# A change to a kernel

A Trainium2 kernel in raw Bass. Each change is traced through the code before it is run; then its result is given, and at the end why.

## The inputs

From the reference program:

~~~python
kernel_name = 'mk_audio_tower_d1_tok_aud1d512_r4_b42581'
~~~

The reference program's inputs, by name, type and shape:

~~~text
x: float32 [32, 120000]
L0_attn_nu: float32 [128]
L0_attn_theta: float32 [128]
L0_attn_gamma_real: float32 [128]
L0_attn_gamma_imag: float32 [128]
L0_ffn_Wr: float32 [128, 8]
L0_ffn_W1: float32 [8, 128, 512]
L0_ffn_b1: float32 [8, 512]
L0_ffn_W2: float32 [8, 512, 128]
L0_ffn_b2: float32 [8, 128]
~~~

## The kernel

This version passes the check below. Parts that the changes do not touch are left out, as marked.

~~~python
from contextlib import ExitStack
import numpy as np
import concourse.bass as bass
from concourse import mybir
ALU = mybir.AluOpType
ACT = mybir.ActivationFunctionType
AX = mybir.AxisListType
F32 = mybir.dt.float32
F16 = mybir.dt.float16
I32 = mybir.dt.int32
U16 = mybir.dt.uint16
P = 128
D = 128
# ... lines 14 to 17 left out
L = 120
# ... lines 19 to 23 left out
E, F, CAP = 8, 512, 1024
FC = F // P
GROUPS = ((0, 32), (32, 64), (64, 128))
# ... lines 27 to 41 left out
WOVEN = 2
# ... lines 43 to 46 left out
LAG = L - 1 + P
# ... lines 48 to 57 left out
def constants():
# ... lines 59 to 61 left out
    basis = (scale * np.cos(np.pi * (2.0 * t + 1.0) * k / (2.0 * D))).astype(np.float32)
# ... lines 63 to 65 left out
    block = np.arange(2 * P).reshape(2, P).T
    base = (block // CHUNKS) * FRAMES + (block % CHUNKS) * L
    unit = np.append(4.0 ** np.arange(ROUNDS - 1, -1, -1), 0.0)
# ... lines 69 to 77 stand in the diff
        "first_of_expert": (p[:, None] == np.arange(E)[None, :]),
        "slot_numbers": p[:, None] + P * np.arange(SLOT_TILES)[None, :],
# ... lines 80 to 84 left out
    table, at = [], {}
    n = 0
    for name, a in parts.items():
        a = np.ascontiguousarray(a, np.float32) if a.dtype != np.float32 else a
        at[name] = (n, n + a.shape[1])
        n += a.shape[1]
        table.append(a)
    return np.concatenate(table, axis=1), at
def half_constants():
# ... lines 94 to 97 left out
    parts = {
# ... lines 99 to 101 left out
        "ones": np.ones((P, P)),
# ... lines 103 to 105 left out
    at, n = {}, 0
    for name, a in parts.items():
        at[name] = (n, n + a.shape[1])
        n += a.shape[1]
    return np.concatenate([a.astype(np.float16) for a in parts.values()], axis=1), at
class Steps:
    def __init__(self, eng):
        self.eng, self.n, self.base = eng, 0, 0
    def one(self):
        self.n += 1
        return 1
    def all(self):
        return self.base + self.n
    def loop(self, start, end, per, peel=False):
        at = self.n
        first = start
        if peel:
            yield start
            assert self.n == at + per, (self.n - at, per)
            first = start + 1
        with self.eng.Fori(first, end) as i:
            self.base, self.n = i * per + (at - start * per), 0
            yield i
            assert self.n == per, (self.n, per)
        self.base, self.n = 0, at + (end - start) * per
# ... lines 131 to 136 left out
def due(value):
    return not isinstance(value, int) or value > 0
def build(nc, x, nu, theta, gamma_r, gamma_i, Wr, W1, b1, W2, b2, out):
    table, at = constants()
    const_dram = nc.inline_tensor(table, name="constants").ap()
# ... lines 142 to 145 left out
    answers = nc.dram_tensor("answers", [2, WEAVES, P * WOVEN], F32).ap()
# ... lines 147 to 152 stand in the diff
            return ctx.enter_context(nc.sbuf_tensor(name, shape, dt))
        const = sb("const", [P, NC1])
        cut = {n: const[:, a:b] for n, (a, b) in at.items()}
        wr_c = sb("wr_c", [P, E])
        mu = sb("mu", [P, 3, 3])
        mu_parts = sb("mu_parts", [P, 4])
# ... lines 159 to 167 left out
        woven = ring_all[:, :, :, :].rearrange("p a b c -> p (a b c)")[:, 0:(LAG + 2 * P) * WOVEN].rearrange(
# ... lines 169 to 175 left out
        wr_place = sb("wr_place", [P, 4, 4, E])
# ... lines 177 to 180 left out
        setup = sb("setup", [P, 6, L + P])
        behind = setup[:, :, :].rearrange("p a b -> p (a b)")[:, 6 * (L + P) - 2 * 20 * HB:]
        pairs_of = behind[:, 0:2 * 9 * HB].rearrange("p (r n) -> p r n", r=2)
        fours_of = behind[:, 2 * 9 * HB:2 * 20 * HB].rearrange("p (r n) -> p r n", r=2)
        par = sb("par", [P, 6])
# ... lines 186 to 189 left out
        w2_ring = sb("w2_ring", [P, 2, FC, D])
# ... lines 191 to 196 stand in the diff
                "xin": [xin_all[:, :, :, :].rearrange("p a b c -> p (a b c)"), 0],
                "setup": [setup[:, :, :].rearrange("p a b -> p (a b)"), 0]}
# ... lines 199 to 223 left out
        half_const = take("setup", half_table.shape[1] // 2).bitcast(F16)
# ... lines 225 to 238 left out
        scores, parts, weight = (take("setup", E * SLOT_TILES).rearrange("p (e m) -> p e m", m=SLOT_TILES)
# ... lines 240 to 249 left out
        banks = ctx.enter_context(nc.psum_tensor("banks", [P, 8, 512], F32))
# ... lines 251 to 253 left out
            return 4 + c % 4
# ... lines 255 to 260 stand in the diff
        rate_ready = sem("rate_ready")
        decay_ready = sem("decay_ready")
        reduced_ready = sem("reduced_ready")
        trig_ready = sem("trig_ready")
        tables_ready = sem("tables_ready")
# ... lines 266 to 268 left out
        wr_sum = sem("wr_sum")
        wr_ready = sem("wr_ready")
        kernel_ready = sem("kernel_ready")
        shift_ready = sem("shift_ready")
        woven_ready = sem("woven_ready")
        powers_ready = sem("powers_ready")
        dve_own = sem("dve_own")
# ... lines 276 to 289 left out
        mu_ready = sem("mu_ready")
        powers_of_mu = sem("powers_of_mu")
# ... lines 292 to 299 left out
        placed = sem("placed")
# ... lines 301 to 357 left out
        R_, ANG, RED, SIN, COS, Q = (setup[:, n, 0:NT] for n in range(6))
        KPAD = setup[:, 0, 0:L - 1 + P]
# ... lines 360 to 366 stand in the diff
                windows = bass.AP(woven.tensor, woven.offset + (SHIFTS - 1 - first) * WOVEN,
                                  [[WOVEN * step, WEAVES], [-WOVEN, PIECE], [1, REACH * WOVEN]])
                sp.dma_start(bass.AP(toeplitz.tensor, first * WEAVES * REACH * WOVEN,
                                     [[REACH * WOVEN, WEAVES], [WEAVES * REACH * WOVEN, PIECE], [1, REACH * WOVEN]]),
                             windows).then_inc(toeplitz_out, 16)
            def state_answers():
                sp.dma_start(bass.AP(answers.tensor, 0, [[P * WOVEN, WEAVES], [WEAVES * P * WOVEN, 2], [1, P * WOVEN]]),
                             bass.AP(woven.tensor, woven.offset + LAG * WOVEN,
                                     [[WOVEN * step, WEAVES], [P * WOVEN, 2], [1, P * WOVEN]])).then_inc(toeplitz_out, 16)
            def weights(e, slot):
                sp.dma_start(w1_ring[:, slot], bass.AP(W1.tensor, e * (D * F) + slot * D * F,
                                                       [[F, D], [1, F]])).then_inc(weights_in[slot], 16)
                sp.dma_start(w2_ring[:, slot], bass.AP(W2.tensor, e * (D * F) + slot * D * F,
                                                       [[D, P], [P * D, FC], [1, D]])).then_inc(weights_in[slot], 16)
            def load_pairs(slot, h, c, pairs=L // 2):
                for q in range(2):
                    sp.dma_start(xin[q * (L // 2):q * (L // 2) + pairs, slot],
                                 frame_pairs(h, c, q, pairs)).then_inc(x_in[slot], 16)
# ... lines 385 to 390 stand in the diff
                        if c == 4:
                            sp.wait_ge(woven_ready, WOVEN + 1)
# ... lines 393 to 396 left out
                else:
                    with sp.Fori(1, CHUNKS // 2 - 1) as cc:
                        for slot in range(2):
                            sp.wait_ge(xt_ready, 8 * cc + (4 * slot + 32 * h - 4))
                            load_pairs(slot, h, 2 * cc + slot)
                sp.wait_ge(xt_ready, 32 * h + 20)
# ... lines 403 to 406 left out
                sp.wait_ge(xt_ready, 32 * h + 24)
# ... lines 408 to 411 left out
                sp.dma_start(xin[last_pair, 1, :, 0:D + TAIL], tail).then_inc(x_in[1], 16)
                sp.dma_start(xin[last_pair, 1, :, D + TAIL:2 * D],
                             zeros_dram.rearrange("(a b) c -> a b c", a=2)).then_inc(x_in[1], 16)
                if h == 0:
                    sp.wait_ge(toeplitz_out, 16 * 7)
                def fill(i, slot, whole=False):
                    if due(8 * i + (2 * slot + 32 * h - 6)):
                        sp.wait_ge(y_ready, 8 * i + (2 * slot + 32 * h - 6))
                    sp.dma_start(ring[L:L + 2, slot].rearrange("p k t -> p (k t)"), bass.AP(
                        answers.tensor, i * (TURN * P) + slot * RING * P,
                        [[D * P, 2], [1, RING * P]])).then_inc(ring_in[slot], 16)
                    for first in range(0, L, SHIFTS):
                        zeros = 0 if whole else first
                        sp.dma_start(lags[first:first + SHIFTS, slot, :, zeros:L, :].rearrange("p g t w -> p g (t w)"), bass.AP(
                            toeplitz.tensor,
                            i * (TURN * REACH) + (slot * RING * REACH + (L - SHIFTS - first + zeros) * WOVEN),
# ... lines 428 to 431 left out
                def move_ends(g):
                    first, end = GROUPS[g]
                    sp.wait_ge(e_copied, 8 * h + end // 16)
                    for ri in range(2):
                        sp.dma_start(e2[first:end, ri, HB:COLS],
                                     ends[ri:97 + ri:32, first // 16:end // 16, :, 0:COLS - HB]).then_inc(e_moved[g], 16)
                def move_states(g):
                    first, end = GROUPS[g]
                    sp.wait_ge(s_ready, 2 * (3 * h + g + 1))
                    for ri in range(2):
                        sp.dma_start(xn[L + ri:L + ri + 1, first:end, :], s2[first:end, ri, :]).then_inc(s_moved[g], 16)
# ... lines 443 to 450 left out
                with sp.Fori(2, D // TURN) as i:
# ... lines 452 to 456 left out
                else:
                    sp.dma_start(b2_all[:, :, :].rearrange("p e d -> p (e d)"),
                                 bass.AP(b2.tensor, 0, [[0, P], [1, E * D]])).then_inc(vectors_in, 16)
                    sp.dma_start(wr_all[:, :, :].rearrange("p d e -> p (d e)"),
                                 bass.AP(Wr.tensor, 0, [[0, P], [1, E * D]])).then_inc(vectors_in, 16)
                    sp.dma_start(b1_rows[:, :], b1.rearrange("e (f p) -> (e f) p", p=P)).then_inc(vectors_in, 16)
                    sp.dma_start(half_const, half_dram).then_inc(vectors_in, 16)
                    for slot in range(2):
                        weights(0, slot)
                sp.wait_ge(y_added, 32 * (h + 1))
                def store_rows(c):
                    rows = LAST if c == CHUNKS - 1 else L
                    sp.dma_start(out_rows(h, c, rows), hid[0:rows, HB * c:HB * (c + 1), :]).then_inc(rows_out[c // 4], 16)
                for c in range(CHUNKS):
                    store_rows(c)
            sp.wait_ge(far_ready, 1)
            for h in range(2):
                sp.dma_start(bass.AP(away_dram.tensor, h * HB * PADDED, [[PADDED, HB], [ROWS * PADDED, E], [1, PADDED]]),
                             far[:, h * PADDED:(h + 1) * PADDED]).then_inc(far_out, 16)
            sp.wait_ge(far_out, 32)
            for part in range(2):
                sp.dma_start(gone[:, part:TB:2, :],
                             bass.AP(away_dram.tensor, part * P * L, [[L, P], [ROWS * PADDED, E], [1, L]])
                             ).then_inc(gone_in, 16)
            with sp.Fori(1, E // 2) as i:
                for slot in range(2):
                    sp.wait_ge(down_ready, i * 4 + (2 * slot - 2))
# ... lines 484 to 501 stand in the diff
                if due(it - 1):
                    act.wait_ge(scales_turned, it - 1)
                act.activation(wide[:, c % 2], small[:, c % 2, 4, :].unsqueeze(2).broadcast_to([L, HB, E]),
                               ACT.Copy).then_inc(wide_ready, 1)
            for h in range(2):
                def copy_xt(n, G):
                    act.wait_ge(xt_ready, G + 1)
                    if due(G - 1):
                        act.wait_ge(h_ready, G - 1)
                    act.activation(xt[:, n % 2], banks[:, n % 2, 0:4 * L].rearrange("p (a b) -> p a b", a=4),
                                   ACT.Copy).then_inc(xt_copied, 1)
                def copy_h(n, slot, G, cc):
                    act.wait_ge(h_ready, G + 1)
# ... lines 515 to 517 left out
                def normalise(c, slot, first, last):
                    if first == DVE_TILES:
                        act.wait_ge(nb_ready, c + (CHUNKS * h + 1))
                    for b in range(first, last):
# ... lines 522 to 527 left out
                def chunk(cc, slot, first=False, last=False):
                    G0 = 8 * cc + (4 * slot + 32 * h)
                    for n in range(4):
                        if not (last and n == 3):
                            copy_xt(n + 1, G0 + (n + 1))
# ... lines 533 to 538 stand in the diff
                    act.wait_ge(l_part, 4 * CHUNKS)
                copy_xt(0, 32 * h)
                if h:
                    act.wait_ge(rows_out[0], 64)
                chunk(0, 0, first=True)
                chunk(0, 1, last=h == 0)
                if h == 0:
                    act.wait_ge(woven_ready, 2)
                    for w in range(1, WOVEN):
                        act.wait_ge(shift_ready, w)
                        act.activation(woven[0:P - w, :, w], banks[0:P - w, 6 + w % 2, 0:LAG + 2 * P],
                                       ACT.Copy).then_inc(woven_ready, 1)
# ... lines 551 to 573 left out
                for c in range(CHUNKS):
                    for n in range(4):
                        G = 4 * c + n + 32 * h
                        act.wait_ge(t2_ready, G + 1)
                        if due(G - 1):
                            act.wait_ge(l_part, G - 1)
# ... lines 580 to 598 left out
            for phase, source in enumerate((upper, lower)):
                for i in turns(act, 0, ROUNDS // 2):
                    for k in range(2):
# ... lines 602 to 604 left out
                        act.wait_ge(sign_ready, 2 * i + (ROUNDS * phase + k + 1))
                        act.activation(counts[:, 2:3], sc[:, 7:8], ACT.Identity, scale=0.5, bias=sc[:, 6:7]
# ... lines 607 to 612 stand in the diff
            act.activation(sc[:, 7:8], sc[:, 7:8], ACT.Gelu)
# ... lines 614 to 644 left out
                    act.activation(parts[:, e:e + 2, :], scores[:, e:e + 2, :], ACT.Exp).then_inc(weight_ready, 2)
# ... lines 646 to 654 stand in the diff
                pe.wait_ge(raw_copied, it + 1)
                pe.transpose(banks[:, logit_bank(c), P:P + L],
                             wide[:, c % 2, :, :].rearrange("p b e -> p (b e)"),
                             cut["identity"][0:L, 0:L]).then_inc(scales_turned, 1)
            for h in range(2):
                def turn(n, G, cc, x1):
# ... lines 661 to 664 left out
                    if due(G - 1):
                        pe.wait_ge(xt_copied, G - 1)
                    spread_rows = banks[:, n % 2, 0:4 * L].rearrange("p (a q j f) -> p a f q j", a=2, q=2, f=2)
                    for i in range(4):
                        a, f = i // 2, i % 2
                        mm = pe.transpose(spread_rows[:, a, f], xin[:, n // 4, 2 * (n % 4) + a, f * D:(f + 1) * D],
# ... lines 671 to 676 stand in the diff
                    if h and n == 2:
                        pe.wait_ge(far_copied, CHUNKS - 2)
                    for i in range(4):
                        mm = pe.matmul(banks[0:L, 2 + n % 4, i * D:(i + 1) * D], xt[:, n % 2, i, :],
                                       cut["basis_t"], start=True, stop=True)
# ... lines 682 to 693 left out
                def shift(w):
                    if w > 2:
                        pe.wait_ge(woven_ready, w)
                    pe.matmul(banks[0:P - w, 6 + w % 2, 0:LAG], cut["identity"][:, w:P], KPAD, start=True, stop=True)
                    pe.matmul(banks[0:P - w, 6 + w % 2, LAG:LAG + 2 * P], cut["identity"][:, w:P],
# ... lines 699 to 704 stand in the diff
                else:
                    eight(0, 160 + 32, last_scales=True)
# ... lines 707 to 712 stand in the diff
                        pe.transpose(banks[0:L, 6 + n, 0:D], src[:, L + 1:NT],
                                     cut["identity"]).then_inc(turned_tables, 1)
# ... lines 715 to 721 left out
                for r in range(8):
                    if r >= 4 or due(8 * h):
                        pe.wait_ge(e_copied, 8 * h + max(r - 3, 0))
                    first, end = next(group for group in GROUPS if 16 * r < group[1])
                    for i in range(4):
                        for j in range(4):
                            k = first + (end - first) // 4 * j + 4 * (r - first // 16) + i
# ... lines 729 to 750 left out
                def turn2(n, c):
# ... lines 752 to 754 left out
                    for j in range(4):
                        mm = pe.transpose(banks[:, n % 2, j * L:(j + 1) * L], hid[:, c * HB + 4 * j + n, :],
                                          cut["identity"][0:L, 0:L])
# ... lines 758 to 768 left out
                pe.wait_ge(placed, 4)
# ... lines 770 to 786 left out
            pe.matmul(banks[:, 1, 0:P], cut["group"], peaks, start=True, stop=True).then_inc(peak_spread, 1)
            pe.wait_ge(vectors_in, 64)
            pe.transpose(banks[:, 2, 0:E * FC], b1_rows[:, :],
                         cut["identity"][0:E * FC, 0:E * FC]).then_inc(b1_turned, 1)
            pe.wait_ge(sum_ready, 1)
            pe.matmul(banks[:, 3, 0:1], cut["group"], sc[:, 4:5], start=True, stop=True).then_inc(sum_spread, 1)
# ... lines 793 to 798 left out
            pe.matmul(banks[:, 5, 0:E], cut["ones"], spread_in[:, 0, :], start=True, stop=True).then_inc(spread_done, 1)
            def offsets(pair):
# ... lines 801 to 807 left out
                pe.matmul(into[:, 8:10], half["ones"], last[:, 1, 0], start=False, stop=True).then_inc(offsets_ready, 1)
# ... lines 809 to 830 left out
            def ffn_turn(n):
                if n < 2 * E:
# ... lines 833 to 835 left out
                    for m in range(4):
                        mm = pe.transpose(banks[:, 0, m * P:(m + 1) * P], normed[:, n // 2 % 2, 4 * (n % 2) + m, :],
                                          cut["identity"])
# ... lines 839 to 861 left out
            for pair in range(PAIRS):
                offsets(pair)
                if pair == 0:
                    pe.wait_ge(spread_in_ready, 2)
                    pe.matmul(banks[:, 5, 2 * E:4 * E], cut["ones"],
# ... lines 867 to 887 left out
            down(2 * E - 1)
        @block.vector
        def _(dve):
            own = Steps(dve)
            dve.memset(banks[0:98, 6:8, :], 0.0)
# ... lines 893 to 909 stand in the diff
                dve.tensor_scalar(Q, ANG, float(1 / TWO_PI), quarter, ALU.mult, ALU.add).then_inc(dve_own, own.one())
                dve.wait_ge(dve_own, own.all())
                dve.tensor_scalar(Q, Q, MAGIC, -MAGIC, ALU.add, ALU.add).then_inc(dve_own, own.one())
                src = ANG
                for part in (C1, C2, C3):
                    dve.wait_ge(dve_own, own.all())
                    dve.scalar_tensor_tensor(dst, Q, -part, src, ALU.mult, ALU.add).then_inc(dve_own, own.one())
                    src = dst
                if n:
                    dve.wait_ge(dve_own, own.all())
# ... lines 920 to 953 stand in the diff
                                       hid[:, bass.ds(c * HB + b, 1), :].rearrange("p a k -> p (a k)"))
                if n == 3:
                    ins.then_inc(dve_own, own.one())
            def moments(slots, ready, with_mean):
# ... lines 958 to 960 left out
                dve.tensor_tensor(diff, mean0, mean1, ALU.subtract).then_inc(dve_own, own.one())
                dve.scalar_tensor_tensor(total, sq0, D * EPS, sq1, ALU.add, ALU.add).then_inc(dve_own, own.one())
                if with_mean:
                    dve.tensor_tensor(mean_sum, mean0, mean1, ALU.add).then_inc(dve_own, own.one())
# ... lines 965 to 968 left out
                dve.tensor_tensor(var, diff, total, ALU.add).then_inc(ready, slots.stop - slots.start)
            def scaled(h, c):
                it = c + CHUNKS * h
                dve.wait_ge(scales_turned, it + 1)
# ... lines 973 to 978 stand in the diff
                        ins = dve.tensor_scalar(xn[0:L, :, bass.ds(c * HB + b, 1)].rearrange("p k a -> p (k a)"),
                                                hid[:, bass.ds(c * HB + b, 1), :].rearrange("p a k -> p (a k)"),
                                                small[:, slot, 4, b:b + 1], small[:, slot, 6, b:b + 1],
                                                ALU.mult, ALU.add)
# ... lines 983 to 987 left out
                def front(cc, slot, first=False, last=False):
                    c = 2 * cc + slot
                    it = c + CHUNKS * h
                    for n in range(4):
                        dve.wait_ge(h_copied, 4 * it + (n + 1))
                        halves_stats(c, slot, n)
                        if n == 1 and not first:
                            bias(c - 1, 1 - slot)
                        if n == 1 and first and h:
                            scaled(0, CHUNKS - 1)
                        if n == 1 and not first:
# ... lines 999 to 1005 left out
                    if not (first or last):
                        dve.wait_ge(nb_ready, c + CHUNKS * h)
                        normalise(c - 1, 1 - slot)
# ... lines 1009 to 1015 stand in the diff
                front(CHUNKS // 2 - 1, 0)
                front(CHUNKS // 2 - 1, 1, last=True)
                bias(CHUNKS - 1, 1)
                def doubled(part, level, far_back, near, dst, done, count):
                    dve.scalar_tensor_tensor(dst, far_back, mu[part, level, 0:1], near,
                                             ALU.mult, ALU.add).then_inc(dve_own, own.one())
                    dve.wait_ge(dve_own, own.all())
                    for ri in range(2):
                        m = (2, 1)[ri]
                        dve.scalar_tensor_tensor(dst[:, ri], far_back[:, 1 - ri], mu[part, level, m:m + 1], dst[:, ri],
                                                 ALU.mult, ALU.add).then_inc(done, count())
# ... lines 1027 to 1041 left out
                def add_products(i):
                    for n in range(8):
                        dve.wait_ge(y_ready, 8 * i + (n + 32 * h + 1))
                        rows = hid[:, :, bass.ds(i * TURN + 4 * n, 4)]
                        dve.tensor_tensor(rows, rows, banks[0:L, 2 + n % 4, :].rearrange("p (k n) -> p n k", k=4),
                                          ALU.add).then_inc(y_added, 1)
                if h == 0:
                    dve.wait_ge(powers_of_mu, 10)
                    dve.wait_ge(woven_ready, WOVEN + 1)
# ... lines 1051 to 1065 left out
                def rows_moments(first, end):
                    if due(end - 2 + CHUNKS * h):
                        dve.wait_ge(rstd2_ready, end - 2 + CHUNKS * h)
                    moments(slice(first % 2, first % 2 + end - first), var2_ready, False)
# ... lines 1070 to 1094 left out
            dve.tensor_tensor(sc[:, 0:1], sc[:, 0:1], sc[:, 8:9], ALU.max).then_inc(dve_own, own.one())
            dve.wait_ge(dve_own, own.all())
# ... lines 1097 to 1102 stand in the diff
            dve.wait_ge(dve_own, own.all())
            dve.tensor_reduce(sc[:, 1:2], peaks_of_expert, AX.X, ALU.max).then_inc(dve_own, own.one())
            dve.wait_ge(dve_own, own.all())
            dve.tensor_scalar(far, far, -1.0, sc[:, 1:2], ALU.mult, ALU.add).then_inc(far_ready, 1)
# ... lines 1107 to 1109 left out
            for phase, source in enumerate((upper, lower)):
                for i in own.loop(0, ROUNDS // 2, 8):
                    for k in range(2):
# ... lines 1113 to 1117 left out
                        dve.scalar_tensor_tensor(marks[1], source, trial[:, k, 1:2], marks[0], ALU.is_lt, ALU.add,
                                                 accum_out=sc[:, 12:13]).then_inc(dve_own, own.one())
                        dve.wait_ge(dve_own, own.all())
                        dve.tensor_scalar(sc[:, 13:14], sc[:, 12:13], PACK_ROUND, -PACK_ROUND,
                                          ALU.add, ALU.add).then_inc(dve_own, own.one())
                        dve.wait_ge(dve_own, own.all())
                        dve.tensor_scalar(counts[:, 0:1], sc[:, 13:14], 1.0 / PACK, None, ALU.mult)
                        dve.tensor_tensor(counts[:, 1:2], sc[:, 12:13], sc[:, 13:14], ALU.subtract
                                          ).then_inc(count_ready, 1)
                        dve.wait_ge(count_spread, turn - phase)
                        dve.scalar_tensor_tensor(passed[:, :], banks[:, 4, 0:3], wanted_below,
                                                 cut["units"][:, bass.ds(i * 6 + 3 * k, 3)], ALU.is_lt, ALU.mult,
                                                 accum_out=delta).then_inc(dve_own, own.one())
                        dve.wait_ge(dve_own, own.all())
                        dve.tensor_scalar(trial[:, 1 - k, :], cut["trials"][:, bass.ds(i * 8 + 4 * (k + 1), 4)],
                                          trial[:, k, 3:4], delta, ALU.add, ALU.add).then_inc(trials_ready, 1)
                dve.wait_ge(trials_ready, (ROUNDS + 1) * (phase + 1))
                dve.tensor_copy(sc[:, 15:16].bitcast(U16)[:, 1 - phase:2 - phase], prefix).then_inc(dve_own, own.one())
                if phase == 0:
# ... lines 1137 to 1141 left out
                    dve.tensor_copy(trial[:, 0, :], cut["trials"][:, 0:4]).then_inc(dve_own, own.one())
# ... lines 1143 to 1147 left out
            dve.tensor_scalar(spread_in[:, 0, :], cut["first_of_expert"], sc[:, 15:16], None, ALU.mult
# ... lines 1149 to 1156 left out
            def extract(pair):
# ... lines 1158 to 1165 left out
                dve.tensor_tensor_scan(flat(numbered[:, pair]), keep[:, :, :].rearrange("p a b -> p (a b)"),
                                       flat(marked_off[:, pair]), 0.0, ALU.mult, ALU.add).then_inc(totals_ready, 1)
# ... lines 1168 to 1191 left out
                for c in range(4):
                    room, start = (bounds[:, n, 4 * pair + c:4 * pair + c + 1] for n in range(2))
                    dve.tensor_scalar(numbered[:, pair, 1, c], numbered[:, pair, 1, c], room, start,
                                      ALU.min, ALU.add).then_inc(dve_own, own.one())
# ... lines 1196 to 1204 left out
            def choose(e):
                for q in range(2):
# ... lines 1207 to 1214 left out
                    dve.tensor_reduce(place[:, 0, :], marked[:, :, :], AX.X, ALU.add).then_inc(dve_own, own.one())
                    dve.scalar_tensor_tensor(place[:, 1, :], base2[:, :, 0], float(P), base2[:, :, 1],
                                             ALU.mult, ALU.add).then_inc(dve_own, own.one())
                    dve.wait_ge(dve_own, own.all())
                    dve.tensor_tensor(index[:, e * SLOT_TILES + 4 * q:e * SLOT_TILES + 4 * q + 4], place[:, 0, :],
                                      place[:, 1, :], ALU.add).then_inc(index_ready, 1)
            def prepare(e):
# ... lines 1222 to 1232 left out
                dve.tensor_tensor(diff, mean0, mean1, ALU.subtract).then_inc(dve_own, own.one())
                dve.tensor_tensor(total, sq0, sq1, ALU.add).then_inc(dve_own, own.one())
                dve.tensor_tensor(mean_sum, mean0, mean1, ALU.add).then_inc(dve_own, own.one())
# ... lines 1236 to 1239 left out
                dve.scalar_tensor_tensor(total, diff, D / 4.0, total, ALU.mult, ALU.add).then_inc(dve_own, own.one())
                dve.wait_ge(dve_own, own.all())
                dve.tensor_scalar(diff, total, 1.0 / D, EPS, ALU.mult, ALU.add).then_inc(dve_own, own.one())
# ... lines 1243 to 1246 left out
                for _ in range(3):
# ... lines 1248 to 1252 left out
                    dve.scalar_tensor_tensor(rstd, square, 1.5, rstd, ALU.add, ALU.mult).then_inc(dve_own, own.one())
                dve.wait_ge(dve_own, own.all())
                dve.scalar_tensor_tensor(shift, mean, -1.0, rstd, ALU.mult, ALU.mult).then_inc(rstd3_ready, 1)
                for m in range(SLOT_TILES):
                    ins = dve.scalar_tensor_tensor(adds[:, e * SLOT_TILES + m, :], found[:, e * SLOT_TILES + m, :],
                                                   mean[:, m:m + 1], wr_all[:, :, e], ALU.subtract, ALU.mult,
# ... lines 1259 to 1263 left out
                dve.tensor_tensor(score, score, spread[:, 0, e:e + 1].broadcast_to([P, SLOT_TILES]),
                                  ALU.subtract).then_inc(score_ready, 1)
            def collect(e):
                for g in range(2):
                    dve.wait_ge(down_ready, 2 * e + g + 1)
                    dve.tensor_tensor(adds[:, e * SLOT_TILES + 4 * g:e * SLOT_TILES + 4 * g + 4, :],
                                      banks[:, 5 + g, :].rearrange("p (m d) -> p m d", m=4),
                                      b2_all[:, e:e + 1, :].broadcast_to([P, 4, D]), ALU.add).then_inc(down_copied, 1)
            def weigh(e, g):
                if g == 0:
                    dve.wait_ge(weight_ready, e + 1)
                    dve.tensor_tensor(weight[:, e, :], parts[:, e, :],
                                      spread[:, 1, e:e + 1].broadcast_to([P, SLOT_TILES]), ALU.mult).then_inc(dve_own, own.one())
# ... lines 1277 to 1279 left out
                dve.tensor_tensor(dst, dst, weight[:, e, 4 * g:4 * g + 4].unsqueeze(2).broadcast_to([P, 4, D]),
# ... lines 1281 to 1308 left out
        @block.gpsimd
# ... lines 1310 to 1329 stand in the diff
                        it = 2 * cc + (slot + CHUNKS * h)
# ... lines 1331 to 1335 left out
                        scale, shift = (small[:, slot, n, ACT_END:HB].unsqueeze(2).broadcast_to([L, HB - ACT_END, D])
# ... lines 1337 to 1339 left out
                        pool.wait_ge(rows_scaled, it + 1)
# ... lines 1341 to 1346 stand in the diff
                    pool.memset(keep[:, :, :], 1.0).then_inc(keep_ready, 1)
# ... lines 1348 to 1364 left out
            def add(e):
                if e:
                    pool.wait_ge(added, 128 * e)
                for m in range(SLOT_TILES):
# ... lines 1369 to 1371 left out
                    pool.indirect_dma_start(rows, bass.IndirectOffsetOnAxis(ap=index[:, n:n + 1], axis=0),
                                            adds[:, n, :], None, compute_op=ALU.add, oob_is_err=True,
# ... lines 1374 to 1378 left out
            for e in range(E):
                add(e)
# ... lines 1381 to 1402 left out
~~~

## The check

Each version is built for the chip and then run in the instruction-level simulator with its race detector on. The run must end, and the outputs must be finite and agree with the reference within bounds. A version can fail by a data race, a semaphore race, a deadlock, NaN or inf, wrong values, a read of memory that it has not written, or a refusal by the build. The simulator fills memory that was never written with NaN and refuses most reads of bytes that still belong to an earlier tile.

## Change 1, to the kernel above

~~~diff
--- before.py
+++ after.py
@@ -69,9 +69,9 @@
     trials = (unit[:, None] * np.array([1, 2, 3, 0]) - np.array([0, 0, 0.5, 0])).reshape(-1)
     units = np.repeat(unit, 3)
     parts = {
-        "basis_t": basis.T,
         "identity": np.eye(P),
         "times": np.tile(times, (P, 1)),
+        "basis_t": basis.T,
         "ones": np.ones((P, P)),
         "group": group,
         "other_group": (group - 1) * 3e38,
@@ -147,6 +147,7 @@
     kept = nc.dram_tensor("kept", [ROWS * FRAMES, D], F32).ap()
     away_dram = nc.dram_tensor("away", [E, ROWS * PADDED], F32).ap()
     NC1 = table.shape[1]
+    EYE, EARLY = at["identity"][1], at["basis_t"][1]
     NT = 2 * L + 1
     with ExitStack() as ctx:
         def sb(name, shape, dt=F32):
@@ -191,6 +192,7 @@
         b2_all = sb("b2_all", [P, E, D])
         wr_all = sb("wr_all", [P, D, E])
         b1_rows = sb("b1_rows", [E * FC, P])
+        par_rows = b1_rows[0:4, :]
         b1_cols = sb("b1_cols", [P, E * FC])
         free = {"hid": [hid_all[:, :, :].rearrange("p a b -> p (a b)"), 0],
                 "xn": [xn_all[:, :, :].rearrange("p a b -> p (a b)"), 0],
@@ -255,6 +257,10 @@
         def sem(name):
             return ctx.enter_context(nc.semaphore(name))
         const_in = sem("const_in")
+        early_in = sem("early_in")
+        rest_in = sem("rest_in")
+        params_turned = sem("params_turned")
+        params_ready = sem("params_ready")
         params_in = sem("params_in")
         wr_in = sem("wr_in")
         a_ready = sem("a_ready")
@@ -360,7 +366,7 @@
         block = ctx.enter_context(nc.Block())
         @block.sync
         def _(sp):
-            sp.dma_start(const[:, :], const_dram[:, 0:NC1]).then_inc(const_in, 16)
+            sp.dma_start(const[:, 0:EYE], const_dram[:, 0:EYE]).then_inc(const_in, 16)
             step = ring_all[:, 0, 0, :].ap[0][0]
             def shifted_kernels(piece):
                 first = piece * PIECE
@@ -385,6 +391,9 @@
             for h in range(2):
                 if h == 0:
                     for c in range(CHUNKS - 2):
+                        if c == 2:
+                            sp.dma_start(const[:, EARLY:NC1], const_dram[:, EARLY:NC1]).then_inc(rest_in, 16)
+                            sp.dma_start(wr_c[:, :], Wr).then_inc(wr_in, 16)
                         if c >= 2:
                             sp.wait_ge(xt_ready, 4 * c - 4)
                         load_pairs(c % 2, h, c)
@@ -484,18 +493,17 @@
                     weights(i * 2, slot)
         @block.scalar
         def _(act):
+            act.dma_start(const[:, EYE:EARLY], const_dram[:, EYE:EARLY]).then_inc(early_in, 16)
             for n, v in enumerate((nu, theta, gamma_r, gamma_i)):
-                act.dma_start(par[:, n:n + 1], v.rearrange("(p a) -> p a", a=1)).then_inc(params_in, 16)
-            act.dma_start(wr_c[:, :], Wr).then_inc(wr_in, 16)
-            act.wait_ge(params_in, 64)
+                act.dma_start(par_rows[n:n + 1, :], v.rearrange("(a p) -> a p", a=1)).then_inc(params_in, 16)
+            act.wait_ge(params_ready, 1)
             act.activation(par[:, 4:5], par[:, 0:1], ACT.Exp).then_inc(a_ready, 1)
-            act.wait_ge(const_in, 16)
+            act.wait_ge(early_in, 16)
             act.wait_ge(rate_ready, 1)
             act.activation(R_, cut["times"], ACT.Exp, scale=par[:, 5:6]).then_inc(decay_ready, 1)
-            act.wait_ge(reduced_ready, 1)
-            act.activation(SIN, RED, ACT.Sin).then_inc(trig_ready, 1)
-            act.wait_ge(reduced_ready, 2)
-            act.activation(COS, ANG, ACT.Sin).then_inc(trig_ready, 1)
+            def sine(n):
+                act.wait_ge(reduced_ready, n + 1)
+                act.activation((SIN, COS)[n], (RED, ANG)[n], ACT.Sin).then_inc(trig_ready, 1)
             def widen(h, c):
                 it = c + CHUNKS * h
                 act.wait_ge(rstd2_ready, it + 1)
@@ -533,6 +541,8 @@
                         copy_h(n, slot, G0 + n, cc)
                         if h and first and n == 0:
                             widen(0, CHUNKS - 1)
+                        if h == 0 and first and n < 2:
+                            sine(n)
                         if n >= 2 and not first:
                             normalise(2 * cc + (slot - 1), 1 - slot, *((DVE_TILES, ACT_MID), (ACT_MID, ACT_END))[n - 2])
                 if h:
@@ -607,6 +617,7 @@
                                        ).then_inc(count_act, 1)
                 if phase == 0:
                     act.activation(lower, words[:, :, 0:1].rearrange("p n a -> p (n a)"), ACT.Copy).then_inc(lower_ready, 1)
+            act.wait_ge(rest_in, 16)
             for n, name in enumerate(("base_high", "base_low")):
                 act.activation(rank[:, :, L + n:L + n + 1].rearrange("p (e h) a -> p h (e a)", h=2),
                                cut[name].unsqueeze(2).broadcast_to([P, 2, E]), ACT.Copy).then_inc(base_ready, 1)
@@ -646,9 +657,8 @@
         @block.tensor
         def _(pe):
             pe.wait_ge(const_in, 16)
-            pe.wait_ge(wr_in, 16)
-            pe.matmul(banks[:, 2, 0:E], cut["ones"], wr_c[:, :], start=True, stop=True).then_inc(wr_sum, 1)
-            pe.wait_ge(wr_ready, 1)
+            pe.wait_ge(params_in, 64)
+            pe.transpose(banks[:, 2, 0:4], par_rows, cut["identity"][0:4, 0:4]).then_inc(params_turned, 1)
             def turn_scales(h, c):
                 it = c + CHUNKS * h
                 pe.wait_ge(wide_ready, it + 1)
@@ -671,6 +681,9 @@
                                           cut["identity"][0:L, 0:L].rearrange("p (q j) -> p q j", q=2))
                     mm.then_inc(xt_ready, 1)
                 def dct(n, G):
+                    if h == 0 and isinstance(G, int) and G == 0:
+                        pe.wait_ge(early_in, 16)
+                        pe.wait_ge(params_ready, 1)
                     pe.wait_ge(xt_copied, G + 1)
                     if due(G - 3):
                         pe.wait_ge(h_copied, G - 3)
@@ -699,6 +712,9 @@
                               setup[:, 3:5, 1:P + 1], start=True, stop=True).then_inc(shift_ready, 1)
                 if h == 0:
                     eight(0, 32)
+                    pe.wait_ge(wr_in, 16)
+                    pe.wait_ge(rest_in, 16)
+                    pe.matmul(banks[:, 6, 0:E], cut["ones"], wr_c[:, :], start=True, stop=True).then_inc(wr_sum, 1)
                     pe.wait_ge(kernel_ready, 4)
                     for w in range(1, WOVEN):
                         shift(w)
@@ -707,6 +723,7 @@
                 for cc in turns(pe, 1, CHUNKS // 2 - 1):
                     eight(cc, 32 * cc + (160 * h + 32))
                 if h == 0:
+                    pe.wait_ge(wr_ready, 1)
                     pe.wait_ge(tables_ready, 2)
                     pe.wait_ge(woven_ready, WOVEN + 1)
                     for n, src in enumerate((ANG, RED)):
@@ -893,17 +910,12 @@
             dve.memset(banks[0:98, 0:2, :], 0.0)
             dve.memset(s2[:, :, 0:HB], 0.0)
             dve.memset(e2[:, :, 0:HB], 0.0)
-            dve.wait_ge(wr_sum, 1)
-            dve.scalar_tensor_tensor(wr_c[:, :], banks[:, 2, 0:E], -1.0 / D, wr_c[:, :],
-                                     ALU.mult, ALU.add).then_inc(wr_ready, 1)
-            dve.memset(wr_place[:, :, :, :], 0.0).then_inc(wr_ready, 1)
-            dve.wait_ge(wr_ready, 2)
-            for n in range(4):
-                dve.tensor_copy(wr_place[:, n, n, :], wr_c[:, :]).then_inc(placed, 1)
-            dve.wait_ge(params_in, 64)
+            dve.wait_ge(params_turned, 1)
+            dve.tensor_copy(par[:, 0:4], banks[:, 2, 0:4]).then_inc(params_ready, 1)
+            dve.wait_ge(params_ready, 1)
             dve.wait_ge(a_ready, 1)
             dve.tensor_scalar(par[:, 5:6], par[:, 4:5], -1.0, None, ALU.mult).then_inc(rate_ready, 1)
-            dve.wait_ge(const_in, 16)
+            dve.wait_ge(early_in, 16)
             dve.tensor_scalar(ANG, cut["times"], par[:, 1:2], None, ALU.mult).then_inc(dve_own, own.one())
             for n, (dst, quarter) in enumerate(((RED, 0.0), (ANG, 0.25))):
                 dve.wait_ge(dve_own, own.all())
@@ -920,34 +932,6 @@
                     dve.tensor_scalar(dst, dst, float(np.pi / 2), None, ALU.add).then_inc(dve_own, own.one())
                 dve.wait_ge(dve_own, own.all())
                 dve.tensor_scalar(dst, dst, PI_IN, -PI_IN, ALU.min, ALU.max).then_inc(reduced_ready, 1)
-            dve.wait_ge(decay_ready, 1)
-            dve.wait_ge(trig_ready, 2)
-            dve.tensor_tensor(ANG, COS, R_, ALU.mult).then_inc(tables_ready, 1)
-            dve.tensor_tensor(RED, SIN, R_, ALU.mult).then_inc(tables_ready, 1)
-            dve.wait_ge(tables_ready, 2)
-            dve.tensor_copy(mu[:, 0, 0:1], ANG[:, L:L + 1]).then_inc(mu_ready, 1)
-            dve.tensor_copy(mu[:, 0, 1:2], RED[:, L:L + 1]).then_inc(mu_ready, 1)
-            dve.tensor_scalar(mu[:, 0, 2:3], RED[:, L:L + 1], -1.0, None, ALU.mult).then_inc(mu_ready, 1)
-            N1 = L + 1
-            dve.tensor_scalar(Q[:, 0:N1], RED[:, 0:N1], par[:, 3:4], None, ALU.mult).then_inc(dve_own, own.one())
-            dve.memset(KPAD[:, 0:L - 1], 0.0).then_inc(dve_own, own.one())
-            dve.memset(KPAD[:, 2 * L - 1:], 0.0)
-            dve.memset(setup[:, 3:5, L + 1:P + 1], 0.0).then_inc(kernel_ready, 1)
-            dve.wait_ge(dve_own, own.all())
-            dve.scalar_tensor_tensor(SIN[:, 0:N1], ANG[:, 0:N1], par[:, 2:3], Q[:, 0:N1],
-                                     ALU.mult, ALU.subtract).then_inc(kernel_ready, 1)
-            dve.wait_ge(kernel_ready, 2)
-            dve.tensor_scalar(Q[:, 0:N1], ANG[:, 0:N1], par[:, 3:4], None, ALU.mult).then_inc(dve_own, own.one())
-            dve.tensor_copy(KPAD[:, L - 1:2 * L - 1], SIN[:, 0:L]).then_inc(kernel_ready, 1)
-            dve.wait_ge(dve_own, own.all())
-            dve.scalar_tensor_tensor(COS[:, 0:N1], RED[:, 0:N1], par[:, 2:3], Q[:, 0:N1],
-                                     ALU.mult, ALU.add).then_inc(dve_own, own.one())
-            dve.wait_ge(dve_own, own.all())
-            dve.tensor_scalar(COS[:, 0:N1], COS[:, 0:N1], -1.0, None, ALU.mult).then_inc(kernel_ready, 1)
-            dve.wait_ge(kernel_ready, 4)
-            dve.tensor_copy(woven[:, 0:LAG, 0], KPAD).then_inc(woven_ready, 1)
-            dve.tensor_copy(woven[:, LAG:LAG + 2 * P, 0].rearrange("p (a b) -> p a b", a=2),
-                            setup[:, 3:5, 1:P + 1]).then_inc(woven_ready, 1)
             def halves_stats(c, slot, n):
                 for b in range(4 * n, 4 * n + 4):
                     ins = dve.bn_stats(stats[:, slot, b, :],
@@ -973,6 +957,43 @@
                 dve.wait_ge(raw_copied, it + 1)
                 part = far[:, c * L + h * PADDED:(c + 1) * L + h * PADDED]
                 dve.tensor_tensor(part, part, banks[:, logit_bank(c), P:P + L], ALU.mult).then_inc(far_copied, 1)
+            def kernel_tables():
+                dve.wait_ge(decay_ready, 1)
+                dve.wait_ge(trig_ready, 2)
+                dve.tensor_tensor(ANG, COS, R_, ALU.mult).then_inc(tables_ready, 1)
+                dve.tensor_tensor(RED, SIN, R_, ALU.mult).then_inc(tables_ready, 1)
+                dve.wait_ge(tables_ready, 2)
+                dve.tensor_copy(mu[:, 0, 0:1], ANG[:, L:L + 1]).then_inc(mu_ready, 1)
+                dve.tensor_copy(mu[:, 0, 1:2], RED[:, L:L + 1]).then_inc(mu_ready, 1)
+                dve.tensor_scalar(mu[:, 0, 2:3], RED[:, L:L + 1], -1.0, None, ALU.mult).then_inc(mu_ready, 1)
+                N1 = L + 1
+                dve.tensor_scalar(Q[:, 0:N1], RED[:, 0:N1], par[:, 3:4], None, ALU.mult).then_inc(dve_own, own.one())
+                dve.memset(KPAD[:, 0:L - 1], 0.0).then_inc(dve_own, own.one())
+                dve.memset(KPAD[:, 2 * L - 1:], 0.0)
+                dve.memset(setup[:, 3:5, L + 1:P + 1], 0.0).then_inc(kernel_ready, 1)
+                dve.wait_ge(dve_own, own.all())
+                dve.scalar_tensor_tensor(SIN[:, 0:N1], ANG[:, 0:N1], par[:, 2:3], Q[:, 0:N1],
+                                         ALU.mult, ALU.subtract).then_inc(kernel_ready, 1)
+                dve.wait_ge(kernel_ready, 2)
+                dve.tensor_scalar(Q[:, 0:N1], ANG[:, 0:N1], par[:, 3:4], None, ALU.mult).then_inc(dve_own, own.one())
+                dve.tensor_copy(KPAD[:, L - 1:2 * L - 1], SIN[:, 0:L]).then_inc(kernel_ready, 1)
+                dve.wait_ge(dve_own, own.all())
+                dve.scalar_tensor_tensor(COS[:, 0:N1], RED[:, 0:N1], par[:, 2:3], Q[:, 0:N1],
+                                         ALU.mult, ALU.add).then_inc(dve_own, own.one())
+                dve.wait_ge(dve_own, own.all())
+                dve.tensor_scalar(COS[:, 0:N1], COS[:, 0:N1], -1.0, None, ALU.mult).then_inc(kernel_ready, 1)
+                dve.wait_ge(kernel_ready, 4)
+                dve.tensor_copy(woven[:, 0:LAG, 0], KPAD).then_inc(woven_ready, 1)
+                dve.tensor_copy(woven[:, LAG:LAG + 2 * P, 0].rearrange("p (a b) -> p a b", a=2),
+                                setup[:, 3:5, 1:P + 1]).then_inc(woven_ready, 1)
+            def router_weights():
+                dve.wait_ge(wr_sum, 1)
+                dve.scalar_tensor_tensor(wr_c[:, :], banks[:, 6, 0:E], -1.0 / D, wr_c[:, :],
+                                         ALU.mult, ALU.add).then_inc(wr_ready, 1)
+                dve.memset(wr_place[:, :, :, :], 0.0).then_inc(wr_ready, 1)
+                dve.wait_ge(wr_ready, 2)
+                for n in range(4):
+                    dve.tensor_copy(wr_place[:, n, n, :], wr_c[:, :]).then_inc(placed, 1)
             for h in range(2):
                 def normalise(c, slot):
                     for b in range(DVE_TILES):
@@ -1009,7 +1030,11 @@
                 if due(32 * h):
                     dve.wait_ge(y_ready, 32 * h)
                 front(0, 0, first=True)
+                if h == 0:
+                    kernel_tables()
                 front(0, 1)
+                if h == 0:
+                    router_weights()
                 for cc in own.loop(1, CHUNKS // 2 - 1, 12):
                     front(cc, 0)
                     front(cc, 1)
@@ -1097,6 +1122,7 @@
             dve.tensor_scalar(peaks, cut["identity"], sc[:, 0:1], None, ALU.mult).then_inc(peak_ready, 1)
             dve.memset(sc[:, 6:7], SEG / 2.0).then_inc(dve_own, own.one())
             dve.memset(wanted_below, CAP - 0.5).then_inc(dve_own, own.one())
+            dve.wait_ge(rest_in, 16)
             dve.tensor_copy(trial[:, 0, :], cut["trials"][:, 0:4]).then_inc(dve_own, own.one())
             dve.wait_ge(peak_spread, 1)
             dve.tensor_tensor(peaks_of_expert, banks[:, 1, 0:P], cut["other_group"], ALU.add).then_inc(dve_own, own.one())
@@ -1310,20 +1336,6 @@
         def _(pool):
             pool.memset(powers[:, :], -0.5).then_inc(powers_ready, 1)
             pool.wait_ge(powers_ready, 1)
-            pool.wait_ge(mu_ready, 3)
-            for level in range(2):
-                if level:
-                    pool.wait_ge(powers_of_mu, 5)
-                real = mu[:, level, 0:1]
-                pool.tensor_tensor(mu_parts[:, 0:2], mu[:, level, 0:2], mu[:, level, 0:2],
-                                   ALU.mult).then_inc(powers_of_mu, 1)
-                pool.tensor_tensor(mu_parts[:, 2:4], mu[:, level, 1:3], real.broadcast_to([P, 2]),
-                                   ALU.mult).then_inc(powers_of_mu, 1)
-                pool.wait_ge(powers_of_mu, 5 * level + 2)
-                pool.tensor_tensor(mu[:, level + 1, 0:1], mu_parts[:, 0:1], mu_parts[:, 1:2],
-                                   ALU.subtract).then_inc(powers_of_mu, 1)
-                pool.tensor_tensor(mu[:, level + 1, 1:3], mu_parts[:, 2:4], mu_parts[:, 2:4],
-                                   ALU.add).then_inc(powers_of_mu, 2)
             for h in range(2):
                 for cc in turns(pool, 0, CHUNKS // 2):
                     for slot in range(2):
@@ -1341,6 +1353,21 @@
                         pool.wait_ge(nb_ready, it + 1)
                         pool.tensor_tensor(xn[0:L, :, last_tiles].rearrange("p k b -> p b k"),
                                            scaled_rows[:, :, :], shift, ALU.add).then_inc(xn_pool, 1)
+                if h == 0:
+                    pool.wait_ge(mu_ready, 3)
+                    for level in range(2):
+                        if level:
+                            pool.wait_ge(powers_of_mu, 5)
+                        real = mu[:, level, 0:1]
+                        pool.tensor_tensor(mu_parts[:, 0:2], mu[:, level, 0:2], mu[:, level, 0:2],
+                                           ALU.mult).then_inc(powers_of_mu, 1)
+                        pool.tensor_tensor(mu_parts[:, 2:4], mu[:, level, 1:3], real.broadcast_to([P, 2]),
+                                           ALU.mult).then_inc(powers_of_mu, 1)
+                        pool.wait_ge(powers_of_mu, 5 * level + 2)
+                        pool.tensor_tensor(mu[:, level + 1, 0:1], mu_parts[:, 0:1], mu_parts[:, 1:2],
+                                           ALU.subtract).then_inc(powers_of_mu, 1)
+                        pool.tensor_tensor(mu[:, level + 1, 1:3], mu_parts[:, 2:4], mu_parts[:, 2:4],
+                                           ALU.add).then_inc(powers_of_mu, 2)
                 if h:
                     for group in range(3):
                         pool.wait_ge(e_moved[group], 32 * 2)
~~~

### Trace

1. Hunks in order.
- `parts`: "identity" first, then "times", then "basis_t". `EYE` and `EARLY` are new column bounds in `const`.
- `par_rows = b1_rows[0:4, :]`. New semaphores `early_in`, `rest_in`, `params_turned`, `params_ready`.
- sync: `const[:, 0:EYE]` goes to `const_in`. At `c == 2` the rest goes to `rest_in` and `wr_c` to `wr_in`.
- scalar: early columns and four parameter rows are loaded, `sine(n)` moves into the first chunk, and `rest_in` is waited on late.
- tensor: transpose of `par_rows` into bank 2. The `wr_sum` matmul moves to bank 6 after `eight(0, 32)`. The `wr_ready` wait moves to before the table transposes. `dct` gains two waits at G == 0.
- vector: the router block and table block become `router_weights` and `kernel_tables`, inside h == 0. There is a new copy to `par`, and `rest_in` is waited on before the `trials` copy.
- gpsimd: the `powers_of_mu` block moves after the h == 0 loop.

2. Column bounds. Identity is 128 wide, so `EYE` = 128. The `R_` operand has width NT = 241, so "times" spans 128..369. "basis_t" spans 369..497, so `EARLY` = 497. The three DMAs cover 0..128, 128..497 and 497..NC1, without a hole. Each piece has its own semaphore, each reaching 16.

3. Readers of the late columns. The tensor engine reads "ones" after `pe.wait_ge(rest_in, 16)`, and "group" later on the same queue. The vector engine reads "trials", "other_group" and "units" after its own `rest_in` wait. Scalar reads `base_high` after its wait. Vector reads "identity" for `peaks` without waiting on `const_in`. It has waited on `params_turned`, which the tensor engine raises after its own `const_in` wait, so that read is ordered. Any further readers in unprinted lines are not judged.

4. Parameters. Each DMA writes one row `par_rows[n:n + 1, :]` of 128 fp32; four times 16 is 64, and the tensor engine waits for 64. The transpose has input [4, 128], identity [4, 4] and output [128, 4] in PSUM bank 2, all fp32, which is legal. Vector copies it to `par[:, 0:4]` after `params_turned` and raises `params_ready` to 1. Scalar waits for that before reading `par[:, 0:1]`. The later DMA of `b1_rows` is in the second half, long after the transpose that `xt_ready` follows. No fault here.

5. Bank 2 again. Does `dct(0)` overwrite it before the vector read? For G == 0, `pe.wait_ge(params_ready, 1)` stands before its matmuls, and `params_ready` comes from the reader. Closed.

6. The removed waits on the tensor queue need a list. Before the change the queue began with `const_in`, `wr_in`, the `wr_sum` matmul in bank 2, then `pe.wait_ge(wr_ready, 1)`. That semaphore came from a vector instruction standing after these:
`dve.memset(banks[0:98, 6:8, :], 0.0)` and `dve.memset(banks[0:98, 0:2, :], 0.0)`.
The vector queue is strict FIFO, so that wait also put both memsets before every later tensor write. After the change the queue begins with `const_in` 16, `params_in` 64 and the transpose into bank 2. All of those semaphores are raised by DMAs; none comes from the vector engine.

7. What does the tensor engine write next? The first `turn` writes `spread_rows = banks[:, n % 2, 0:4 * L]`, hence bank 0, partitions 0..127, columns 0..479 for n = 0. Could the new `params_ready` wait in `dct` precede it? `dct(0)` also waits `xt_copied` >= 1. That comes from `copy_xt(0, 0)`, which waits `xt_ready` >= 1, raised only by `turn`. So the first `turn` must be issued before `dct(0)` gets past its waits; otherwise nothing advances. At G = 0 the wait `if due(G - 1)` is skipped. The input side, `load_pairs(0, 0, 0)`, is issued by sync without any wait for c = 0.

8. Does anything else order the bank 0 memset before this transpose? The memset has no `then_inc`. The first vector increment on the printed path is `params_ready`, on the copy that follows the memsets. Scalar's copy from bank 0 waits only on `xt_ready` in its printed lines, although scalar has by then waited on `params_ready`; that wait orders scalar's read but not the earlier tensor write. Four lines at the head of `turn` are unprinted and unchanged, so they cannot name `params_ready`. The four memsets raise nothing, and the vector's next step waits for `params_turned`. On the printed lines the vector write to bank 0, partitions 0..97, and the tensor write to bank 0 are unordered. Bank 1 is met by the second `turn`, also possibly ahead of `dct(0)`. The Trainium skill's PSUM page says two engines on one bank and quadrant at once is a collision, and that the chip does not arbitrate. It also matters for values: a late memset would wipe transposed rows.

9. Bank 6. `wr_sum` writes bank 6 after `eight(0, 32)`, which lies behind the `params_ready` wait, so the bank 6 to 7 memset is ordered. With WOVEN = 2 the only `shift` is w = 1, in bank 7. The next printed write to bank 6, the table transposes, waits `wr_ready` 1, raised by the reader. Clean.

10. Cycles. Scalar's `sine(0)` follows `copy_h` of n = 0 and needs `reduced_ready` 1, which vector reaches before `front(0, 0)`. `sine(1)` follows likewise. `kernel_tables` after `front(0, 0)` then finds `trig_ready` 2. Scalar's woven copies wait `woven_ready` 2 from that block. Sync issues `rest_in` and `wr_c` before its c = 2 wait `xt_ready` 4, so the `rest_in` wait is met. Its c = 4 wait of `woven_ready` 3 needs only the first eight tiles and those loads. No cycle appears.

11. gpsimd. `mu_ready` 3 is reached in `kernel_tables` before the later fronts; `powers_of_mu` reaches 5 and then 10, and vector waits for 10 only after its chunk loop. The `dve_own` counts move with their instructions, all before `own.loop` starts, so they stay consistent.

12. Weighing. Column splits, parameter path, bank 2 and bank 6 are ordered, and no deadlock is found. The removal of the early `wr_ready` wait leaves the opening memset of banks 0 and 1 unordered with the first transposes. That holds on every schedule as a missing order, and a race detector should meet it at the first chunk, before any output is compared. The remaining doubt is the unprinted head of `turn`. The forecast is a data race in PSUM.

Verdict before the run: it fails with a data race (chance of passing: 8 in 100).

### Result

The version failed with a data race.

~~~text
PsumBankConflict: PSUM bank conflict (core 0): PE WRITE(banks) and the earlier DVE WRITE(banks) both use PSUM bank 0, partitions 0-31, and nothing orders them: the earlier instruction is DVE instruction #2 and engine PE is only synchronized with DVE instructions through #0.
Prior Instruction I-4667 : DVE Memset out=[dt.float32@banks_set:[[4096, 98], [1, 1024]]] mode=Const constant=0 
Current Instruction I-1944 :  PE Matmult wait:S[x_in0]>=32 out=[dt.float32@banks_set:[[4096, 128], [2, 120]]] in=[dt.float32@const_set:[[964, 120], [1, 120]], dt.float32@xin_set:[[4096, 120], [1, 128]]] start_tensor_calc=True stop_tensor_calc=True is_transpose=True tile_size=(128, 128) tile_position=(0, 0) 
~~~

## Trying a fix

Steps 6 to 8 found it: the message's DVE instruction #2 is the `banks[0:98, 0:2, :]` memset, and the Matmult waiting on `x_in0` is `turn`'s first transpose. A repair must carry that memset to the tensor queue; its own semaphore spares the first `turn` the `params_ready` round trip.

~~~diff
--- before.py
+++ after.py
@@ -262,4 +262,5 @@
         params_turned = sem("params_turned")
         params_ready = sem("params_ready")
+        opening_cleared = sem("opening_cleared")
         params_in = sem("params_in")
         wr_in = sem("wr_in")
@@ -660,4 +661,5 @@
             pe.wait_ge(params_in, 64)
             pe.transpose(banks[:, 2, 0:4], par_rows, cut["identity"][0:4, 0:4]).then_inc(params_turned, 1)
+            pe.wait_ge(opening_cleared, 1)
             def turn_scales(h, c):
                 it = c + CHUNKS * h
@@ -908,5 +910,5 @@
             own = Steps(dve)
             dve.memset(banks[0:98, 6:8, :], 0.0)
-            dve.memset(banks[0:98, 0:2, :], 0.0)
+            dve.memset(banks[0:98, 0:2, :], 0.0).then_inc(opening_cleared, 1)
             dve.memset(s2[:, :, 0:HB], 0.0)
             dve.memset(e2[:, :, 0:HB], 0.0)
~~~

The wait precedes every `turn`, and the increment sits on the second bank memset, so banks 0, 1, 6 and 7 are all covered by vector queue order. The memset waits for nothing, so no cycle arises; the semaphore has one increment and one wait. One more semaphore is a small risk. The larger doubt is a fault hidden behind this first conflict, such as an unprinted reader of the late constant columns. Chance of passing: 80 in 100.

The patched version passed the check.

The pass confirms that ordering the bank 0 and 1 memset before the first `turn` removes the conflict, and that no further fault shows behind it in this check; the patched version was not run on a chip. It cures the fault. Only the wait of the first transposes on that opening memset is given back; the column split, the parameter rows and the moved blocks stay.

## Why change 1 failed

The rule is the PSUM page's: accesses by two engines to one bank and quadrant need an order. Before the change `pe.wait_ge(wr_ready, 1)` gave it, because the vector queue is FIFO and raised `wr_ready` behind its opening memsets. A chip is exposed too: the page gives `PSUM_COLLISION` with mostly dropped vector writes, and a late memset would zero transposed rows. Whether the DMA latency would hide the overlap was not run.

The trace in hindsight. Steps 6 to 8 decided it and hold. Step 8 rested on the unprinted head of `turn`; the message settles that doubt, since it finds nothing ordering the memset before this transpose. The patched version supports the clean findings on bank 2, the router matmul in bank 6, the column split and the absence of a cycle under this check. It does not test alone step 9's order for the memset of banks 6 and 7, which the wait on `opening_cleared` now covers as well through the vector queue's order.

To carry over. When a change moves or removes an early cross-engine wait, list every earlier instruction of the signalling engine that it also covered, such as unsignalled PSUM memsets, and find what now orders each before the waiting engine's first conflicting access; for PSUM that is any access to the same bank and quadrant.
